# A change to a kernel

A Trainium2 kernel in Tile. Each change is traced through the code before it is run; then its result is given, and at the end why.

## The reference

~~~python
import numpy as np
import jax
import jax.numpy as jnp
def _softmax(x, axis=-1):
    return jax.nn.softmax(x, axis=axis)
def _gelu(x):
    return jax.nn.gelu(x, approximate=True)
def _silu(x):
    return jax.nn.silu(x)
def _sigmoid(x):
    return jax.nn.sigmoid(x)
def _layernorm(x, axis=-1, eps=1e-05):
    m = jnp.mean(x, axis=axis, keepdims=True)
    v = jnp.var(x, axis=axis, keepdims=True)
    return (x - m) / jnp.sqrt(v + eps)
def _scatter_add(tgt, idx, src, axis=0):
    return tgt.at[idx].add(src)
def _segment_sum(src, seg, n):
    return jax.ops.segment_sum(src, seg, n)
kernel_name = 'mk_adaln_d1_jaxref_r4_bd6188'
def setup_inputs(seed: int=0):
    np.random.seed(seed)
    _w = jnp.asarray
    def _L0_attn_setup():
        import jax, jax.numpy as jnp
        import numpy as np
        D_MODEL = 256
        N_HEADS = 16
        SEQ_LEN = 512
        BATCH = 4
        D_HEAD = D_MODEL // N_HEADS
        key = jax.random.key(seed)
        ks = jax.random.split(key, 5)
        s = 1.0 / np.sqrt(D_MODEL)
        x = jax.random.normal(ks[0], (BATCH, SEQ_LEN, D_MODEL), dtype=jnp.float32)
        W_qkv = jax.random.uniform(ks[1], (3 * D_MODEL, D_MODEL), jnp.float32, -s, s)
        b_qkv = jax.random.uniform(ks[2], (3 * D_MODEL,), jnp.float32, -s, s)
        W_o = jax.random.uniform(ks[3], (D_MODEL, D_MODEL), jnp.float32, -s, s)
        b_o = jax.random.uniform(ks[4], (D_MODEL,), jnp.float32, -s, s)
        return {'x': x, 'W_qkv': W_qkv, 'b_qkv': b_qkv, 'W_o': W_o, 'b_o': b_o}
    _L0_attn_in = _L0_attn_setup()
    def _L0_ffn_setup():
        import jax, jax.numpy as jnp
        import numpy as np
        D_MODEL, D_FF, N_EXPERTS, TOP_K = (256, 512, 8, 2)
        B, S = (2, 512)
        key = jax.random.key(seed)
        k1, k2, k3, k4 = jax.random.split(key, 4)
        scale = 0.02
        return {'x': jax.random.normal(k1, (B, S, D_MODEL), dtype=jnp.float32), 'gate_w': jax.random.normal(k2, (D_MODEL, N_EXPERTS), dtype=jnp.float32) * scale, 'w1': jax.random.normal(k3, (N_EXPERTS, D_MODEL, D_FF), dtype=jnp.float32) * scale, 'w2': jax.random.normal(k4, (N_EXPERTS, D_FF, D_MODEL), dtype=jnp.float32) * scale}
    _L0_ffn_in = _L0_ffn_setup()
    _L0_c = _w((lambda *s: np.random.randn(*s).astype(np.float32) * 0.05)(4, 256))
    _L0_wmod = _w((lambda *s: np.random.randn(*s).astype(np.float32) * 0.05)(256, 6 * 256) * 256 ** (-0.5))
    _d = {'L0_attn_x': _L0_attn_in['x'], 'L0_attn_W_qkv': _L0_attn_in['W_qkv'], 'L0_attn_b_qkv': _L0_attn_in['b_qkv'], 'L0_attn_W_o': _L0_attn_in['W_o'], 'L0_attn_b_o': _L0_attn_in['b_o'], 'L0_ffn_gate_w': _L0_ffn_in['gate_w'], 'L0_ffn_w1': _L0_ffn_in['w1'], 'L0_ffn_w2': _L0_ffn_in['w2'], 'L0_c': _L0_c, 'L0_wmod': _L0_wmod}
    _x0 = _d['L0_attn_x']
    _d['L0_attn_x'] = jax.random.normal(jax.random.fold_in(jax.random.key(seed), 1), (4, 1024, 256), dtype=_x0.dtype)
    del _x0
    return _d
def reference(L0_attn_x, L0_attn_W_qkv, L0_attn_b_qkv, L0_attn_W_o, L0_attn_b_o, L0_ffn_gate_w, L0_ffn_w1, L0_ffn_w2, L0_c, L0_wmod):
    def _L0_attn_ref(x, W_qkv, b_qkv, W_o, b_o):
        import jax, jax.numpy as jnp
        import numpy as np
        D_MODEL = 256
        N_HEADS = 16
        SEQ_LEN = 512
        BATCH = 4
        D_HEAD = D_MODEL // N_HEADS
        b, t, d = x.shape
        qkv = x @ W_qkv.T + b_qkv
        qkv = qkv.reshape(b, t, 3, N_HEADS, D_HEAD)
        Q, K, V = jnp.moveaxis(qkv, 2, 0)
        Q = Q.transpose(0, 2, 1, 3)
        K = K.transpose(0, 2, 1, 3)
        V = V.transpose(0, 2, 1, 3)
        scores = jnp.einsum('bhqd,bhkd->bhqk', Q, K) / np.sqrt(D_HEAD)
        causal = jnp.triu(jnp.full((t, t), -jnp.inf, dtype=scores.dtype), k=1)
        attn = jax.nn.softmax(scores + causal, axis=-1)
        O = jnp.einsum('bhqk,bhkd->bhqd', attn, V)
        O = O.transpose(0, 2, 1, 3).reshape(b, t, d)
        return O @ W_o.T + b_o
    def _L0_ffn_ref(x, gate_w, w1, w2):
        import jax, jax.numpy as jnp
        import numpy as np
        D_MODEL, D_FF, N_EXPERTS, TOP_K = (256, 512, 8, 2)
        B, S = (2, 512)
        router_logits = jnp.einsum('bsd,de->bse', x, gate_w)
        top_logits, top_idx = jax.lax.top_k(router_logits, TOP_K)
        top_w = jax.nn.softmax(top_logits, axis=-1)
        combine = jnp.sum(jax.nn.one_hot(top_idx, N_EXPERTS, dtype=x.dtype) * top_w[..., None], axis=-2)
        h = jax.nn.silu(jnp.einsum('bsd,edf->ebsf', x, w1))
        y = jnp.einsum('ebsf,efd->ebsd', h, w2)
        out = jnp.einsum('ebsd,bse->bsd', y, combine)
        return out
    x = L0_attn_x
    mod = (_silu(L0_c) @ L0_wmod).reshape(L0_c.shape[0], 6, 1, -1)
    sa, ca, ga, sb, cb, gb = (mod[:, 0], mod[:, 1], mod[:, 2], mod[:, 3], mod[:, 4], mod[:, 5])
    ga = (2 * (ga >= 0) - 1) * jnp.maximum(jnp.abs(ga), 0.25)
    gb = (2 * (gb >= 0) - 1) * jnp.maximum(jnp.abs(gb), 0.25)
    h = _layernorm(x, axis=-1) * (1 + ca) + sa
    x = x + ga * _L0_attn_ref(h, L0_attn_W_qkv, L0_attn_b_qkv, L0_attn_W_o, L0_attn_b_o)
    h = _layernorm(x, axis=-1) * (1 + cb) + sb
    x = x + gb * _L0_ffn_ref(h, L0_ffn_gate_w, L0_ffn_w1, L0_ffn_w2)
    return x
_drawn_inputs = setup_inputs
def setup_inputs(seed=0):
    import zlib
    import numpy as np
    out = dict(_drawn_inputs(seed))
    spreads = {}
    factors = {'L0_attn_W_qkv': 7.467,
     'L0_attn_b_qkv': 8.0,
     'L0_attn_W_o': 5.903,
     'L0_attn_b_o': 21.513,
     'L0_ffn_gate_w': 4.912,
     'L0_ffn_w1': 4.274,
     'L0_ffn_w2': 4.233,
     'L0_c': 3.062,
     'L0_wmod': 3.011}
    for name, (base, spread) in spreads.items():
        noise = np.random.default_rng([zlib.crc32(name.encode()), seed]).standard_normal(out[name].shape)
        drawn = base * np.exp(spread * noise) if base else spread * noise
        out[name] = jnp.asarray(drawn.astype(out[name].dtype))
    for name, factor in factors.items():
        out[name] = (out[name] * factor).astype(out[name].dtype)
    return out
~~~

## The kernel

This version passes the check below. Parts that the changes do not touch are left out, as marked.

~~~python
from collections import deque
from contextlib import ExitStack
import concourse.bass as bass
import concourse.tile as tile
from concourse import mybir
from concourse.masks import make_identity
from concourse._compat import with_exitstack
F32 = mybir.dt.float32
I32 = mybir.dt.int32
BF16 = mybir.dt.bfloat16
AF = mybir.ActivationFunctionType
ALU = mybir.AluOpType
AX = mybir.AxisListType
PSUM = bass.MemoryType.PSUM
DRAM = bass.MemoryType.DRAM
P = 128
D = 256
NDC = D // P
H = 16
DH = D // H
HW = 32
NQD = H * HW // P
E = 8
FF = 512
NFC = FF // P
BLK = 256
RW = D + 3
EPS = 1e-5
MASKED = -(2.0**127)
SCALE = 1.0 / DH**0.5
def layer_norm_pieces(nc, pool, x_b, eps, tag):
    nt = x_b.shape[1]
    mv = pool.tile([P, nt, 2], F32, tag=f"mv{tag}", name=f"mv{tag}")
    rs = pool.tile([P, nt], F32, tag=f"rs{tag}", name=f"rs{tag}")
    def stats(t):
        st = pool.tile([P, 6], F32, tag=f"st{tag}", name=f"st{tag}")
        nc.vector.bn_stats(st, x_b[:, t, :])
        nc.vector.bn_aggr(mv[:, t, :], st)
    def inverse():
        ve = pool.tile([P, nt], F32, tag=f"ve{tag}", name=f"ve{tag}")
        nc.vector.tensor_scalar(ve, mv[:, :, 1], EPS, None, ALU.add)
        nc.scalar.activation(rs, mv[:, :, 1], AF.Sqrt, bias=eps)
        nc.vector.reciprocal(rs, rs)
        nw = pool.tile([P, nt], F32, tag=f"nw{tag}", name=f"nw{tag}")
        nc.vector.tensor_tensor(nw, rs, rs, ALU.mult)
        nc.vector.tensor_tensor(nw, nw, ve, ALU.mult)
        nc.vector.tensor_scalar(nw, nw, -0.5, 1.5, ALU.mult, ALU.add)
        nc.vector.tensor_tensor(rs, rs, nw, ALU.mult)
    return (mv, rs), [lambda t=t: stats(t) for t in range(nt)] + [inverse]
def normalized(nc, pool, x_b, mv, rs, half, tag):
    xn = pool.tile([P, 4, D], F32, tag=f"xn{tag}", name=f"xn{tag}")
    for i in range(4):
        t = 4 * half + i
        nc.vector.tensor_scalar(
            xn[:, i, :], x_b[:, t, :], mv[:, t, 0:1], rs[:, t : t + 1], ALU.subtract, ALU.mult
        )
    return xn
def transposed(nc, ps, xn, dc, ident, out, scale, bias):
    for i in range(4):
        nc.tensor.transpose(ps[:, i * P : (i + 1) * P], xn[:, i, dc * P : (dc + 1) * P], ident)
    nc.scalar.activation(out, ps, AF.Identity, bias=bias, scale=scale)
# ... lines 62 to 79 left out
):
    nc = tc.nc
    B, T, _ = x.shape
    NT = T // P
    NH = T // 512
    NTOK = B * T
    NB = (2 * NTOK - E) // BLK + E
    EARLY = -(-(2 * (NTOK - T) - E * (BLK - 1)) // BLK)
    ROWS = NTOK + BLK
    JUNK = E * ROWS
    const = ctx.enter_context(tc.tile_pool(name="const", bufs=1))
    xpool = ctx.enter_context(tc.tile_pool(name="xpool", bufs=1))
    dram = ctx.enter_context(tc.tile_pool(name="dram", bufs=1, space=DRAM))
    slots = dram.tile([JUNK + BLK, RW], F32, name="slots")
    blank = dram.tile([BLK, RW], F32, name="blank")
    mods = dram.tile([B, 4, D], F32, name="mods")
    def ctile(shape, name, dtype=F32):
        return const.tile(shape, dtype, tag=name, name=name)
    xs = [xpool.tile([P, NT, D], F32, tag=f"x{b}", name=f"x{b}") for b in range(B)]
# ... lines 99 to 128 left out
    before, ones = ctile([P, P], "before"), ctile([P, P], "ones")
# ... lines 130 to 135 left out
    def counted(pattern, name, base=0, channel=0):
        shape = [P, *(n for _, n in pattern)]
        i = ctile(shape, name + "_i", I32)
        nc.gpsimd.iota(i, pattern=pattern, base=base, channel_multiplier=channel)
        f = ctile(shape, name)
        nc.gpsimd.tensor_copy(f, i)
        return i, f
# ... lines 143 to 160 left out
    with tc.tile_pool(name="setup", bufs=1) as sp, tc.tile_pool(name="setup2", bufs=2) as sp2, tc.tile_pool(
        name="setup_ps", bufs=2, space=PSUM
    ) as sps:
        sc = sp.tile([P, NDC, B], F32, name="sc")
        nc.scalar.dma_start(out=sc, in_=cT.rearrange("(c p) b -> p c b", p=P))
        wm = sp.tile([P, NDC, 6 * D], F32, name="wm")
        nc.scalar.dma_start(out=wm, in_=wmod.rearrange("(c p) n -> p c n", p=P))
        for w, w_s in ((wq, wq_s), (wk, wk_s)):
            padded = sp2.tile([P, NDC, H, HW], F32, name="padded")
# ... lines 170 to 172 left out
        ps_m = sps.tile([P, 4, B], F32, name="ps_m")
# ... lines 174 to 181 left out
        rest = sp.tile([B, 4, D], F32, name="rest")
        for n in range(2):
            ps_g = sps.tile([B, 512], F32, name="ps_g")
# ... lines 185 to 190 left out
        rows = sp.tile([B, 4, D], F32, name="rows")
        g = rest[:, 0:4:3, :]
        sg = sp.tile([B, 2, D], F32, name="sg")
        nc.gpsimd.tensor_scalar(sg, g, 0.0, 2.0, ALU.is_ge, ALU.mult)
        nc.vector.scalar_tensor_tensor(g, g, -1.0, g, ALU.mult, ALU.max)
        nc.vector.tensor_scalar(g, g, 0.25, None, ALU.max)
        nc.vector.scalar_tensor_tensor(rows[:, 0:2, :], sg, -1.0, g, ALU.add, ALU.mult)
        nc.gpsimd.tensor_scalar(rows[:, 2, :], rest[:, 2, :], 1.0, None, ALU.add)
        nc.gpsimd.tensor_copy(rows[:, 3, :], rest[:, 1, :])
        nc.scalar.dma_start(out=mods, in_=rows)
    with tc.tile_pool(name="fill", bufs=1) as fp:
        fill = fp.tile([P, BLK // P, RW], F32, name="fill")
# ... lines 203 to 206 left out
        for rows in (blank, slots[JUNK : JUNK + BLK, :]):
            nc.scalar.dma_start(out=rows.rearrange("(p j) d -> p j d", p=P), in_=fill)
    rp = ctx.enter_context(tc.tile_pool(name="rp", bufs=1))
    route = {}
    def tmp(name, shape, dtype=F32):
        return rp.tile(shape, dtype, tag=name, name=name)
    def apart(inst, group, others, reason):
        for o in others:
            tc.declare_no_dep(inst, group=o, reason=reason)
        tc.add_to_no_dep_group(group, inst)
    def in_order(inst):
        tc.keep_in_program_order(inst)
    def route_pieces(b, misc):
        def begin():
            route["md"] = tmp("md", [P, 2, D])
            for k in range(2):
                nc.sync.dma_start(out=route["md"][:, k, :], in_=mods[b, 2 + k, :].partition_broadcast(P))
            route["hr"] = tmp("hr", [P, NT, RW])
            route["lg"] = tmp("lg", [P, NT, E])
            route["ln"], route["ln_pieces"] = layer_norm_pieces(nc, rp, xs[b], eps, "b")
        def ln(*ks):
            for k in ks:
                route["ln_pieces"][k]()
        def row(t):
            mv, rs = route["ln"]
            r = route["hr"][:, t, 0:D]
            in_order(nc.vector.scalar_tensor_tensor(
                r, xs[b][:, t, :], mv[:, t, 0:1], route["md"][:, 0, :], ALU.subtract, ALU.mult
            ))
            nc.vector.scalar_tensor_tensor(r, r, rs[:, t : t + 1], route["md"][:, 1, :], ALU.mult, ALU.add)
        def turned(half, dc):
            if dc == 0:
                route["h2T"] = tmp("h2T", [P, NDC, 512])
            ps = misc()
            for i in range(4):
                nc.tensor.transpose(
                    ps[:, i * P : (i + 1) * P], route["hr"][:, 4 * half + i, dc * P : (dc + 1) * P], ident
                )
            nc.scalar.copy(route["h2T"][:, dc, :], ps)
        def logits(half):
            ps = misc()
            for i in range(4):
                for dc in range(NDC):
                    nc.tensor.matmul(
                        ps[:, i * E : (i + 1) * E], route["h2T"][:, dc, i * P : (i + 1) * P], gw[:, dc, :],
                        start=(dc == 0), stop=(dc == NDC - 1),
                    )
            nc.vector.tensor_copy(
                route["lg"][:, 4 * half : 4 * half + 4, :],
                ps[:, 0 : 4 * E].rearrange("p (i e) -> p i e", e=E),
            )
        def compare():
            lg = route["lg"]
            other = lg.unsqueeze(2).to_broadcast([P, NT, E, E])
            own = lg.unsqueeze(3).to_broadcast([P, NT, E, E])
            route["gt"], route["eq"] = tmp("gt", [P, NT, E, E]), tmp("eq", [P, NT, E, E])
            in_order(nc.vector.tensor_tensor(route["gt"], other, own, ALU.is_gt))
            nc.vector.tensor_tensor(route["eq"], other, own, ALU.is_equal)
        def count():
            gt, eq = route["gt"], route["eq"]
            in_order(nc.vector.tensor_tensor(eq, eq, lower.unsqueeze(1).to_broadcast([P, NT, E, E]), ALU.mult))
            nc.vector.tensor_tensor(gt, gt, eq, ALU.add)
        def ranks():
            route["rank"] = tmp("rank", [P, NT, E])
            in_order(nc.vector.tensor_reduce(route["rank"], route["gt"], AX.X, ALU.add))
            route["sels"], route["tops"] = [None] * 2, [None] * 2
            select(0)
        def select(k):
            route["sels"][k] = s = tmp(f"sel{k}", [P, NT, E])
            in_order(nc.vector.tensor_scalar(s, route["rank"], float(k), None, ALU.is_equal))
            pr = tmp("pr", [P, NT, E])
            nc.vector.tensor_tensor(pr, s, route["lg"], ALU.mult)
            route["tops"][k] = top = tmp(f"top{k}", [P, NT])
            nc.vector.tensor_reduce(top, pr, AX.X, ALU.add)
        def second():
            select(1)
            tops = route["tops"]
            route["ex"] = ex = tmp("ex", [P, NT])
            nc.vector.tensor_tensor(ex, tops[1], tops[0], ALU.subtract)
            nc.scalar.activation(ex, ex, AF.Exp)
        def shares():
            ex, wa = route["ex"], tmp("wa", [P, NT])
            in_order(nc.vector.tensor_scalar(wa, ex, 1.0, None, ALU.add))
            nc.vector.reciprocal(top_w[:, b, 0, :], wa)
            nc.vector.tensor_tensor(top_w[:, b, 1, :], top_w[:, b, 0, :], ex, ALU.mult)
            route["both"] = tmp("both", [P, NT, E])
            nc.vector.tensor_tensor(route["both"], route["sels"][0], route["sels"][1], ALU.add)
        def sums():
            if b > 0:
                in_order(nc.vector.tensor_copy(cumt[:, 0, :], cumt[:, NT, :]))
            for t in range(NT):
                nc.vector.tensor_tensor(cumt[:, t + 1, :], cumt[:, t, :], route["both"][:, t, :], ALU.add)
        def place():
            sels, both = route["sels"], route["both"]
            ps = misc()[:, 0 : NT * E]
# ... lines 302 to 311 left out
            route["slot"], route["sloti"] = slot, tmp("sloti", [P, 2, NT], I32)
        def send(k, t):
            hr, at = route["hr"], route["sloti"][:, k, t : t + 1]
            if t == 0:
                if k == 0:
                    in_order(nc.gpsimd.tensor_copy(hr[:, :, D].bitcast(I32), token[:, b, :]))
                    in_order(nc.gpsimd.tensor_copy(hr[:, :, D + 2], batch[:, b, :]))
                in_order(nc.gpsimd.tensor_copy(hr[:, :, D + 1], top_w[:, b, k, :]))
            in_order(nc.scalar.copy(at, route["slot"][:, k, t : t + 1]))
            sent = nc.gpsimd.indirect_dma_start(
                out=slots, out_offset=bass.IndirectOffsetOnAxis(ap=at, axis=0), in_=hr[:, t, :], in_offset=None,
            ).ins
            reason = "no two tokens have the same slot, and none has a slot of an earlier full block or a blank"
            if b < B - 1:
                apart(sent, "sent", ("sent",), reason)
            else:
                apart(sent, "last", ("sent", "last", "early", "blanks"), reason)
        work = [
            (begin,), (ln, 0, 1), (ln, 2, 3), (ln, 4, 5), (ln, 6, 7), (ln, NT),
            (row, 0), (row, 1), (row, 2), (row, 3), (row, 4, turned, 0, 0), (row, 5, turned, 0, 1),
            (row, 6, logits, 0), (row, 7), (turned, 1, 0), (turned, 1, 1), (logits, 1), (compare,),
            (count,), (ranks,), (second,), (shares,), (sums,), (place,),
        ]
        return [piece_of(w) for w in work], [lambda k=k, t=t: send(k, t) for k in range(2) for t in range(NT)]
    def piece_of(words):
        calls = []
        for w in words:
            if callable(w):
                calls.append((w, []))
            else:
                calls[-1][1].append(w)
        return lambda: [f(*a) for f, a in calls]
    def counts(misc):
        ps = misc()[:, 0:E]
        nc.tensor.matmul(ps, ones, cumt[:, NT, :], start=True, stop=True)
        count = tmp("count", [P, E])
        nc.vector.tensor_copy(count, ps)
        return count
    def n_blocks(count, least, name):
        n = NTOK // BLK
        first = tmp("first_n", [P, n])
        nc.vector.tensor_scalar(first, steps, float(least), None, ALU.add)
        more = tmp("more", [P, E, n])
        nc.vector.tensor_tensor(
            more, count.unsqueeze(2).to_broadcast([P, E, n]), first.unsqueeze(1).to_broadcast([P, E, n]), ALU.is_ge
        )
        nb = tmp(name, [P, E])
        nc.vector.tensor_reduce(nb, more, AX.X, ALU.add)
        return nb
    def ends_of(nb):
        ends = tmp("ends", [P, E, E])
        nc.vector.tensor_tensor(ends, nb.unsqueeze(1).to_broadcast([P, E, E]), upto, ALU.mult)
        end = tmp("end", [P, E])
        nc.vector.tensor_reduce(end, ends, AX.X, ALU.add)
        return end
    def fill_table(table, nb, end, skip):
# ... lines 368 to 377 left out
        nc.vector.tensor_tensor(width, width, nb, ALU.add)
        nc.vector.tensor_tensor(past, past, width.unsqueeze(1).to_broadcast([P, n, E]), ALU.mult)
        nc.vector.tensor_reduce(first, past, AX.X, ALU.add)
        nc.vector.scalar_tensor_tensor(first, blocks[:, 0:n], skip[:, 0:1], first, ALU.add, ALU.subtract)
        nc.vector.tensor_scalar(first, first, float(BLK), None, ALU.mult)
        nc.vector.tensor_scalar(live, expert, float(E), None, ALU.is_lt)
        nc.vector.tensor_tensor(first, first, live, ALU.mult)
        nc.vector.scalar_tensor_tensor(first, expert, float(ROWS), first, ALU.mult, ALU.add)
        nc.vector.tensor_scalar(expert, expert, float(E - 1), None, ALU.min)
        nc.vector.tensor_copy(table[:, 0, :], expert)
        nc.vector.tensor_copy(table[:, 1, :], first)
    def early_pieces(misc):
        def ends():
            route["full"] = n_blocks(counts(misc), BLK, "full")
            route["end"] = ends_of(route["full"])
        def table():
            nc.vector.memset(taken, 0.0)
            fill_table(tables[0], route["full"], route["end"], taken)
        def rest():
            ahead = tmp("ahead", [P, E])
            nc.vector.tensor_tensor(ahead, route["end"], route["full"], ALU.subtract)
            nc.vector.tensor_scalar(ahead, ahead, -1.0, float(EARLY), ALU.mult, ALU.add)
            nc.vector.tensor_scalar(ahead, ahead, 0.0, None, ALU.max)
            nc.vector.tensor_tensor(taken[:, 0:E], ahead, route["full"], ALU.min)
            nc.vector.tensor_copy(taken[:, E : E + 1], taken[:, E - 1 : E])
        return [ends, table, rest]
    def late_table(misc):
        route["count"] = count = counts(misc)
        at = tmp("blanks", [P, E])
        nc.vector.tensor_tensor(at, count, ebase, ALU.add)
        nc.vector.tensor_copy(blank_at, at)
        nb = n_blocks(count, 1, "part")
        nc.vector.tensor_tensor(nb, nb, taken[:, 0:E], ALU.subtract)
        fill_table(tables[1], nb, ends_of(nb), taken)
    def blanks(first):
        for e in (first, first + 1):
            r = nc.values_load(
                blank_at[0:1, e : e + 1], engines=[mybir.EngineType.SP], min_val=e * ROWS,
                max_val=e * ROWS + NTOK, skip_runtime_bounds_check_because="counts are made on the chip",
            )
            filled = nc.sync.dma_start(out=slots[bass.ds(r, BLK), :], in_=blank).ins
            apart(filled, "blanks", ("sent", "last", "early", "blanks"), "blanks lie behind the tokens")
    NJ = BLK // P
    gb = xs[0][:, 0:B, :]
    def number(i, k, top, engine):
        table, at = (tables[0], i) if i < EARLY else (tables[1], i - EARLY)
        return nc.values_load(
            table[0:1, k, at : at + 1], engines=[engine], min_val=0, max_val=top,
            skip_runtime_bounds_check_because="the table is made on the chip",
        )
    def fetch_rows(i, xb):
        r = number(i, 1, JUNK, mybir.EngineType.SP)
        got = nc.sync.dma_start(
            out=xb, in_=slots[bass.ds(r, BLK), :].rearrange("(p j) d -> p j d", j=NJ)
        ).ins
        if i < EARLY:
            apart(got, "early", ("last", "blanks"), "a full block has no later tokens and no blanks")
    def load_weights(i, wa, wb):
        e = number(i, 0, E - 1, mybir.EngineType.SP)
        nc.sync.dma_start(out=wa, in_=w1[bass.ds(e, 1)].rearrange("a (c p) f -> p (a c) f", p=P))
        nc.sync.dma_start(out=wb, in_=w2[bass.ds(e, 1)].rearrange("a (c p) d -> p (a c) d", p=P))
        return wa, wb
    def gates_of(xb, share, gs):
        nc.vector.tensor_tensor(
            share, batches, xb[:, :, D + 2 : D + 3].to_broadcast([P, NJ, B]), ALU.is_equal
        )
        nc.vector.tensor_tensor(share, share, xb[:, :, D + 1 : D + 2].to_broadcast([P, NJ, B]), ALU.mult)
        for j in range(NJ):
            nc.vector.tensor_scalar(gs[:, j, :], gb[:, 0, :], share[:, j, 0:1], None, ALU.mult)
            for b in range(1, B):
                nc.vector.scalar_tensor_tensor(
                    gs[:, j, :], gb[:, b, :], share[:, j, b : b + 1], gs[:, j, :], ALU.mult, ALU.add
                )
        return gs
    def turned(xb, ps, xt):
        for dc in range(NDC):
            for j in range(NJ):
                nc.tensor.transpose(ps[:, dc, j * P : (j + 1) * P], xb[:, j, dc * P : (dc + 1) * P], ident)
        nc.vector.tensor_copy(xt, ps)
        return xt
    def hidden(xt, w, bank, hs):
        for f2 in range(NFC // 2):
            ps = bank()
            for k in range(2):
                fc = 2 * f2 + k
                for dc in range(NDC):
                    nc.tensor.matmul(
                        ps[:, k, :], w[:, dc, fc * P : (fc + 1) * P], xt[:, dc, :],
                        start=(dc == 0), stop=(dc == NDC - 1),
                    )
            nc.scalar.activation(hs[:, 2 * f2 : 2 * f2 + 2, :], ps, AF.Silu)
        return hs
# ... lines 470 to 484 left out
    FIRST = 2
    with ExitStack() as actx:
        def pool(name, bufs, **kw):
            return actx.enter_context(tc.tile_pool(name=name, bufs=bufs, **kw))
# ... lines 489 to 498 left out
        dnp = actx.enter_context(tc.tile_pool(name="dnp", bufs=3, space=DRAM))
        ps_sc = pool("ps_sc", 7, space=PSUM)
        ps_av = pool("ps_av", 1, space=PSUM)
        def atile(shape, name):
            return apool.tile(shape, F32, tag=name, name=name)
        def load(ap_in, shape, name, eng=nc.sync):
            t = atile(shape, name)
            eng.dma_start(out=t, in_=ap_in)
            return t
# ... lines 508 to 518 left out
        wo_s = atile([P, 2, D], "wo_s")
# ... lines 520 to 522 left out
        bo_s = load(wo[DH : DH + 1, :].to_broadcast([P, D]), [P, D], "bo_s")
        nc.sync.dma_start(out=gw, in_=gate_w.rearrange("(c p) e -> p c e", p=P))
        NU = B * NQD
# ... lines 526 to 539 left out
        zrows = dnp.tile([4, T], F32, tag="zrows", name="zrows")
        nc.sync.dma_start(out=zrows, in_=qTs[0][0:4, :])
        st = {}
        def bank(name):
            return ps_sc.tile([P, 512], F32, tag="sc", name=name)
        def misc():
            return bank("ps_mi")
        def ln_pieces(b):
            def begin():
                st["ln", b], pieces = layer_norm_pieces(nc, small, xs[b], eps, "a")
                for f in pieces:
                    f()
                st["hT", b] = htp.tile([P, NDC, T], F32, tag="hT", name="hT")
            def piece(half, dc):
                def run():
                    if dc == 0:
                        st["xn", b] = normalized(nc, xnp, xs[b], *st["ln", b], half, "a")
                    transposed(
                        nc, misc(), st["xn", b], dc, ident,
                        st["hT", b][:, dc, half * 512 : (half + 1) * 512],
                        scale1[:, dc, b : b + 1], modT[:, dc, b : b + 1],
                    )
                return run
# ... lines 563 to 565 left out
            def piece(t):
                def run():
                    ps = misc()
                    for dc in range(NDC):
                        nc.tensor.matmul(
                            ps[:, 0:D], st["hT", b][:, dc, t * P : (t + 1) * P], wv_s[:, dc, :],
                            start=(dc == 0), stop=(dc == NDC - 1),
                        )
                    nc.vector.tensor_tensor(
                        vaug[b % 2][:, t, :, 0:DH],
                        ps[:, 0:D].rearrange("p (h d) -> p h d", d=DH),
                        bv_s.rearrange("p (h d) -> p h d", d=DH),
                        ALU.add,
                    )
                return run
            return [piece(t) for t in range(NT)]
        def qk_pieces(b, c):
            def piece(which, part):
                def run():
                    if part == 0:
                        st[which, b, c] = qkc.tile([P, T], F32, tag=which, name=which)
                    w = wq_s if which == "qc" else wk_s
                    cols = slice(part * 256, (part + 1) * 256)
                    ps = misc()[:, 0:256]
                    for dc in range(NDC):
                        nc.tensor.matmul(
                            ps, w[:, dc, c * P : (c + 1) * P], st["hT", b][:, dc, cols],
                            start=(dc == 0), stop=(dc == NDC - 1),
                        )
                    bias, scale = (bq_s, SCALE) if which == "qc" else (bk_s, 1.0)
                    nc.scalar.activation(
                        st[which, b, c][:, cols], ps, AF.Identity, bias=bias[:, c : c + 1], scale=scale
                    )
                return run
            return [piece(w, part) for part in range(T // 256) for w in ("qc", "kc")]
        def spread(u):
            def run():
                b, qd = divmod(u, NQD)
                nc.sync.dma_start(out=qTs[u % 3][DH : P : HW, :], in_=zrows)
                for src, dst in ((st["qc", b, qd // 2], qTs[u % 3]), (st["kc", b, qd // 2], kTs[u % 3])):
                    for j in range(4):
                        r = 64 * (qd % 2) + DH * j
                        nc.sync.dma_start(out=dst[HW * j : HW * j + DH, :], in_=src[r : r + DH, :])
            return run
# ... lines 610 to 612 left out
        def m_step(u, i, j):
# ... lines 614 to 623 left out
            if not last:
                if ("mf", u) not in st:
                    st["mf", u] = mxp.tile([P, 4, 4], F32, tag="mf", name="mf")
                nc.vector.tensor_reduce(st["mf", u][:, j, qt - 4 : qt - 3], ps, AX.X, ALU.max)
                return
            if ("mx", u, half) not in st:
                st["mx", u, half] = mxp.tile([P, 4, 4], F32, tag="mx", name="mx")
# ... lines 631 to 635 left out
        def max_rows(u, half):
            def run():
                ps = misc()[0:16, 0:P]
                nc.tensor.transpose(ps, st["mx", u, half].rearrange("p j i -> p (j i)"), ident)
                rows = mxp.tile([16, P], F32, tag="rows", name="rows")
                nc.scalar.copy(rows, ps)
                nc.sync.dma_start(
                    out=qTs[u % 3][DH : P : HW, half * 512 : (half + 1) * 512], in_=rows
                )
            return run
        s_steps = [(qb, kt) for qb in range(NH) for kt in range(4 * qb + 4)]
        def s_step(u, i, j):
            qb, kt = s_steps[i]
            r0 = max(0, kt - 4 * qb) * P
            n = 512 - r0
            ps = bank("ps_s")
            r = HW * j
            nc.tensor.matmul(
                ps[:, 0:n], kTs[u % 3][r : r + HW, kt * P : (kt + 1) * P],
                qTs[u % 3][r : r + HW, qb * 512 + r0 : (qb + 1) * 512], start=True, stop=kt < 4 * qb,
            )
            return ps
        def weigh(i, scores):
            qb, kt = s_steps[i]
            n = 512 - max(0, kt - 4 * qb) * P
            if kt >= 4 * qb:
                for ps in scores:
                    nc.tensor.matmul(ps[:, 0:P], qmask, unit, start=False, stop=True)
            return [exponential(ps, n) for ps in scores]
        def exponential(ps, n):
            pt = pp.tile([P, 512], F32, tag="pt", name="pt")
            nc.scalar.activation(pt[:, 0:n], ps[:, 0:n], AF.Exp)
            return pt
        def av_step(u, i, pts):
# ... lines 670 to 672 left out
            if kt == 0:
                st["av"] = ps_av.tile([P, 512], F32, tag="av", name="av")
# ... lines 675 to 683 left out
            ot = nrm.tile([P, 512], F32, tag="ot", name="ot")
            nc.scalar.copy(ot, av)
            if ("oc", b, qd // 2) not in st:
                st["oc", b, qd // 2] = ocp.tile([P, T], F32, tag="oc", name="oc")
            oc = st["oc", b, qd // 2]
            at = 64 * (qd % 2)
            sums = nrm.tile([P, 16], F32, tag="sums", name="sums")
# ... lines 691 to 694 left out
            def invert():
                in_order(nc.vector.reciprocal(sums, sums))
                inv = dnp.tile([4, 512], F32, tag="inv", name="inv")
                nc.sync.dma_start(out=inv.rearrange("j (c i) -> (j c) i", i=16), in_=sums)
                rec = nrm.tile([P, 512], F32, tag="rec", name="rec")
                nc.sync.dma_start(
                    out=rec[at : at + 64, :], in_=inv.unsqueeze(1).to_broadcast([4, DH, 512])
                )
                st["rec", u, qb] = rec
            def divide():
                rec = st.pop(("rec", u, qb))
                nc.gpsimd.tensor_tensor(
                    oc[at : at + 64, cols], oc[at : at + 64, cols], rec[at : at + 64, :], ALU.mult
                )
            return [invert, divide]
        def gate_pieces(b):
            def begin():
                st["ga"] = ga = wgp.tile([P, D], F32, tag="ga", name="ga")
                nc.sync.dma_start(out=ga, in_=mods[b, 0, :].partition_broadcast(P))
                st["wg", b] = wgp.tile([P, 2, D], F32, tag="wg", name="wg")
            def weigh():
                ga = st["ga"]
                in_order(nc.gpsimd.tensor_tensor(
                    st["wg", b], wo_s, ga.unsqueeze(1).to_broadcast([P, 2, D]), ALU.mult
                ))
                nc.gpsimd.tensor_tensor(ga, bo_s, ga, ALU.mult)
            def add(t):
                in_order(nc.gpsimd.tensor_tensor(xs[b][:, t, :], xs[b][:, t, :], st["ga"], ALU.add))
            return [begin, weigh] + [lambda t=t: add(t) for t in range(NT)]
        def wo_pieces(b):
            def piece(t):
                def run():
                    ps = misc()
                    for c in range(2):
                        nc.tensor.matmul(
                            ps[:, 0:D], st["oc", b, c][:, t * P : (t + 1) * P], st["wg", b][:, c, :],
                            start=(c == 0), stop=(c == 1),
                        )
                    nc.vector.tensor_tensor(xs[b][:, t, :], xs[b][:, t, :], ps[:, 0:D], ALU.add)
                    if t % 4 == 3:
                        at = slice(t - 3, t + 1)
                        begun = nc.sync.dma_start(out=out_view[b, :, at, :], in_=xs[b][:, at, :]).ins
                        if b < B - 1:
                            apart(begun, "begun", ("begun",), "each token is written once")
                        else:
                            others = "begun", "begun last", *(f"block{i}" for i in range(FIRST))
                            apart(begun, "begun last", others, "the first blocks have no tokens of the last batch")
                return run
            return [piece(t) for t in range(NT)]
# ... lines 744 to 753 left out
        def first_pieces():
            def load(i):
                w = xs[1 + i].rearrange("p t d -> p (t d)")
                kc = qkc.tile([P, T], F32, tag="kc", name="kc")
                xb = kc[:, 0 : NJ * RW].rearrange("p (j d) -> p j d", d=RW)
                fetch_rows(i, xb)
                half = NDC * FF
                wa, wb = load_weights(
                    i, w[:, 0:half].rearrange("p (c f) -> p c f", f=FF),
                    w[:, half : 2 * half].rearrange("p (c d) -> p c d", d=D),
                )
                first[i].update(xb=xb, wa=wa, wb=wb)
            def prepare(i):
                if i == 0:
                    h = st["first hs"] = htp.tile([P, NDC, T], F32, tag="hT", name="hT")
                    for k in range(FIRST):
                        first[k]["hs"] = h[:, k, :].rearrange("p (c n) -> p c n", n=BLK)
                    for name in ("xt", "y"):
                        qc = qkc.tile([P, T], F32, tag="qc", name="qc")
                        for k in range(FIRST):
                            first[k][name] = qc[:, 512 * k : 512 * (k + 1)].rearrange("p (a n) -> p a n", n=BLK)
                f = first[i]
                share = mxp.tile([P, 4, 4], F32, tag="mf", name="mf")[:, 0:NJ, 0:B]
                gs = xs[0][:, B + NJ * i : B + NJ * (i + 1), :]
                f["xt"] = turned(f["xb"], misc().rearrange("p (c n) -> p c n", n=BLK), f["xt"])
                f["gs"] = gates_of(f["xb"], share, gs)
            def loads():
                for i in range(FIRST):
                    load(i)
            return [*early_pieces(misc), loads, lambda: None] + [lambda i=i: prepare(i) for i in range(FIRST)]
        def first_hidden(i):
            f = first[i]
            hidden(f["xt"], f["wa"], lambda: misc().rearrange("p (c n) -> p c n", n=BLK), f["hs"])
        def first_answer(i):
            f = first[i]
            ps = misc().rearrange("p (j d) -> p j d", d=D)
            answered(i, f["xb"], f["hs"], f["wb"], f["gs"], ps, f["y"])
        todo = deque([max_rows(0, 1)])
        soon = deque()
        gates, choices, sends = deque(), deque(), deque()
        pending = None
        step = 0
        def finish(av):
            for k, f in enumerate(av_step(*av)):
                soon.append((step + 3 + 2 * k, f))
        for u in range(NU):
            b, qd = divmod(u, NQD)
            if u + 2 < NU:
                spread(u + 2)()
            if qd == 0 and b + 1 < B:
                st["rest"] = ln_pieces(b + 1) + qk_pieces(b + 1, 0), v_pieces(b + 1) + qk_pieces(b + 1, 1)
            if b + 1 < B:
                one, two = st["rest"]
                todo.extend((one[:10], one[10:], two[:10], two[10:])[qd])
            if qd == 1 and 0 < b < B - 1:
                todo.extend(wo_pieces(b - 1))
            if qd == 2 and b < B - 1:
                gates.extend(gate_pieces(b))
            if u == NU - 2:
                for k in range(B):
                    nc.sync.dma_start(out=gb[:, k, :], in_=mods[k, 1, :].partition_broadcast(P))
            if qd == 2 and 0 < b < B - 1:
                choices, sends = map(deque, route_pieces(b - 1, misc))
            for i in range(len(s_steps)):
                if (b, qd, i) == (B - 1, 0, 7):
                    todo.extend(wo_pieces(b - 1))
                if (b, qd, i) == (B - 1, 1, 2):
                    choices, sends = map(deque, route_pieces(b - 1, misc))
                    ends, table, rest, *loads = first_pieces()
                    for k, f in enumerate((ends, table, rest)):
                        sends[k] = lambda f=f, send=sends[k]: (send(), f())
                    sends.extend(loads)
                if (b, qd, i) == (B - 1, 1, 4):
                    gates.extend(gate_pieces(b))
                pts, scores = [], []
                for j in range(4):
                    scores.append(s_step(u, i, j))
                    if u + 1 < NU:
                        m_step(u + 1, i, (j + 2) % 4)
                    if j % 2:
                        pts.extend(weigh(i, scores[j - 1 :]))
                    if j == 1 and pending is not None:
                        finish(pending)
                if u + 1 < NU and m_steps[i] == (4, 0):
                    todo.appendleft(max_rows(u + 1, 0))
                pending = u, i, pts
                while soon and soon[0][0] <= step:
                    soon.popleft()[1]()
                if todo:
                    todo.popleft()()
                if gates:
                    gates.popleft()()
                sending = not choices
                for _ in range(2 if qd == NQD - 1 or b == B - 1 else 1):
                    if choices:
                        choices.popleft()()
                if sends and sending:
                    sends.popleft()()
                step += 1
            while b + 1 < B and len(todo) > 1:
                todo.popleft()()
            if u + 1 < NU:
                todo.appendleft(max_rows(u + 1, 1))
        finish(pending)
        late = wo_pieces(B - 1)
# ... lines 859 to 869 left out
    with ExitStack() as ectx:
        def pool(name, bufs, **kw):
            return ectx.enter_context(tc.tile_pool(name=name, bufs=bufs, **kw))
        AHEAD = 3
        LOADED = FIRST + E
# ... lines 875 to 884 left out
        w1_s = kept.tile([P, E, NDC, FF], F32, name="w1_s")
        w2_s = kept.tile([P, E, NFC, D], F32, name="w2_s")
        def misc():
            return ps_x.tile([P, 512], F32, tag="x", name="ps_r")
        def fetch(i):
            xb = xbp.tile([P, NJ, RW], F32, tag="xb", name="xb")
            fetch_rows(i, xb)
            if i < LOADED:
                return xb, *load_weights(i, *weights())
            return xb, lambda: number(i, 0, E - 1, mybir.EngineType.Activation), None
        def weights():
            wa = wp.tile([P, NDC, FF], F32, tag="wa", name="wa")
            return wa, wp.tile([P, NFC, D], F32, tag="wb", name="wb")
        def copied(number):
            e = number()
            wa, wb = weights()
            nc.scalar.copy(wa, w1_s[:, bass.ds(e, 1)].rearrange("p a c f -> p (a c) f"))
            nc.scalar.copy(wb, w2_s[:, bass.ds(e, 1)].rearrange("p a c d -> p (a c) d"))
            return wa, wb
        choices, sends = route_pieces(B - 1, misc)
        sends = deque(choices + sends + [lambda: late_table(misc)])
        sends.extend(lambda e=e: blanks(e) for e in range(0, E, 2))
        def send_on():
            if sends:
                sends.popleft()()
        fetched = deque(fetch(i) for i in range(FIRST, FIRST + AHEAD))
        ready, last = None, None
        for i in range(FIRST, NB + 2):
            if i == EARLY - AHEAD:
                while sends:
                    sends.popleft()()
            if i < NB:
                xb, wa, wb = fetched.popleft()
                if i >= LOADED:
                    wa, wb = copied(wa)
                xt = turned(
                    xb, ps_x.tile([P, NDC, BLK], F32, tag="x", name="ps_x"),
                    xtp.tile([P, NDC, BLK], F32, tag="xt", name="xt"),
                )
                gs = gates_of(
                    xb, gp.tile([P, NJ, B], F32, tag="share", name="share"),
                    gp.tile([P, NJ, D], F32, tag="gs", name="gs"),
# ... lines 927 to 935 left out
            if ready is not None and i <= NB:
                xt1, xb1, wa1, wb1, gs1 = ready
                hs = hidden(
                    xt1, wa1, lambda: ps_h.tile([P, 2, BLK], F32, tag="h", name="ps_h"),
                    hp.tile([P, NFC, BLK], F32, tag="hs", name="hs"),
                )
            send_on()
            if last is not None:
                answered(
                    *last, ps_y.tile([P, NJ, D], F32, tag="y", name="ps_y"),
                    yp.tile([P, NJ, D], F32, tag="y", name="y"),
                )
            if i < FIRST + 4:
                send_on()
            last = (i, xb1, hs, wb1, gs1) if ready is not None and i <= NB else None
            ready = new
def kernel(**inputs):
    import numpy as np
    import concourse.bacc as bacc
    from concourse.bass_utils import run_bass_kernel_spmd
    a = {k[3:]: np.asarray(v) for k, v in inputs.items()}
    def by_head(m):
        padded = np.zeros((H, HW, m.shape[1]), m.dtype)
        padded[:, :DH] = m.reshape(H, DH, -1)
        return padded
    w_qkv, b_qkv = a["attn_W_qkv"], a["attn_b_qkv"][:, None]
    bk = by_head(b_qkv[D : 2 * D])
    bk[:, DH] = 1.0
    wo = by_head(np.ascontiguousarray(a["attn_W_o"].T))
    wo[0, DH] = a["attn_b_o"]
    laid = {
        "x": a["attn_x"],
        "wq": by_head(w_qkv[:D]).reshape(H * HW, D).T,
        "wk": by_head(w_qkv[D : 2 * D]).reshape(H * HW, D).T,
        "wv": w_qkv[2 * D :].T,
        "bq": by_head(b_qkv[:D]).reshape(NQD, P).T,
        "bk": bk.reshape(NQD, P).T,
        "bv": a["attn_b_qkv"][2 * D :],
        "wo": wo.reshape(H * HW, D),
        "cT": a["c"].T,
        "wmod": a["wmod"],
        "gate_w": a["ffn_gate_w"],
        "w1": a["ffn_w1"],
        "w2": a["ffn_w2"],
    }
    nc = bacc.Bacc("TRN2", target_bir_lowering=False, num_devices=1)
    arrays, args = {}, []
    for name, v in laid.items():
        v = np.ascontiguousarray(v)
        arrays[f"in_{name}_dram"] = v
        args.append(
            nc.dram_tensor(f"in_{name}_dram", v.shape, mybir.dt.from_np(v.dtype), kind="ExternalInput").ap()
        )
    args.append(nc.dram_tensor("out_0_dram", laid["x"].shape, F32, kind="ExternalOutput").ap())
    with tile.TileContext(nc) as tc:
        adaln_block_kernel(tc, *args)
    r = run_bass_kernel_spmd(nc, [arrays], core_ids=[0])
    return r.results[0]["out_0_dram"]
~~~

## The check

Each version is built for the chip and then run in the instruction-level simulator with its race detector on. The run must end, and the outputs must be finite and agree with the reference within bounds. A version can fail by a data race, a semaphore race, a deadlock, NaN or inf, wrong values, a read of memory that it has not written, or a refusal by the build. The simulator fills memory that was never written with NaN and refuses most reads of bytes that still belong to an earlier tile. Tile gives a tile its slot at its first write; tiles of one tag take their slots in the order in which the code first writes them, while other ready work may be reordered; a deadlock over slots is found when the kernel is built. The race detector takes semaphore waits and drains, with what follows from them, as order. Queue order serves between TensorE's matmuls and transposes, except in the row-tile case below; on another engine it does not order a compute instruction's write after an earlier compute instruction's read, whatever the distance. It also counts as data races, when nothing orders them, two engines on one PSUM bank and 32-partition quadrant, reads included; two matmuls from different row tiles of one tiling mode into one bank and quadrant; and two Pool instructions in which different Q7 cores both read or both write the same 16 partitions, the cores being counted from each operand's start partition. A wait on an engine's compute instruction covers its earlier compute instructions. Most reads of SBUF or PSUM bytes last written under another tensor's name are refused, padding included.

## Change 1, to the kernel above

~~~diff
--- before.py
+++ after.py
@@ -207,7 +207,6 @@
         for rows in (blank, slots[JUNK : JUNK + BLK, :]):
             nc.scalar.dma_start(out=rows.rearrange("(p j) d -> p j d", p=P), in_=fill)
     rp = ctx.enter_context(tc.tile_pool(name="rp", bufs=1))
-    route = {}
     def tmp(name, shape, dtype=F32):
         return rp.tile(shape, dtype, tag=name, name=name)
     def apart(inst, group, others, reason):
@@ -217,17 +216,18 @@
     def in_order(inst):
         tc.keep_in_program_order(inst)
     def route_pieces(b, misc):
+        route = {}
         def begin():
             route["md"] = tmp("md", [P, 2, D])
             for k in range(2):
                 nc.sync.dma_start(out=route["md"][:, k, :], in_=mods[b, 2 + k, :].partition_broadcast(P))
-            route["hr"] = tmp("hr", [P, NT, RW])
-            route["lg"] = tmp("lg", [P, NT, E])
             route["ln"], route["ln_pieces"] = layer_norm_pieces(nc, rp, xs[b], eps, "b")
         def ln(*ks):
             for k in ks:
                 route["ln_pieces"][k]()
         def row(t):
+            if t == 0:
+                route["hr"], route["lg"] = tmp("hr", [P, NT, RW]), tmp("lg", [P, NT, E])
             mv, rs = route["ln"]
             r = route["hr"][:, t, 0:D]
             in_order(nc.vector.scalar_tensor_tensor(
@@ -327,12 +327,12 @@
             else:
                 apart(sent, "last", ("sent", "last", "early", "blanks"), reason)
         work = [
-            (begin,), (ln, 0, 1), (ln, 2, 3), (ln, 4, 5), (ln, 6, 7), (ln, NT),
+            (begin, ln, 0, 1), (ln, 2, 3), (ln, 4, 5), (ln, 6, 7), (ln, NT),
             (row, 0), (row, 1), (row, 2), (row, 3), (row, 4, turned, 0, 0), (row, 5, turned, 0, 1),
             (row, 6, logits, 0), (row, 7), (turned, 1, 0), (turned, 1, 1), (logits, 1), (compare,),
-            (count,), (ranks,), (second,), (shares,), (sums,), (place,),
+            (count,), (ranks,), (second,), (shares,), (sums,), (place, send, 0, 0),
         ]
-        return [piece_of(w) for w in work], [lambda k=k, t=t: send(k, t) for k in range(2) for t in range(NT)]
+        return [piece_of(w) for w in work], [lambda k=k, t=t: send(k, t) for k in range(2) for t in range(NT) if (k, t) != (0, 0)]
     def piece_of(words):
         calls = []
         for w in words:
@@ -387,6 +387,7 @@
         nc.vector.tensor_copy(table[:, 0, :], expert)
         nc.vector.tensor_copy(table[:, 1, :], first)
     def early_pieces(misc):
+        route = {}
         def ends():
             route["full"] = n_blocks(counts(misc), BLK, "full")
             route["end"] = ends_of(route["full"])
@@ -402,7 +403,7 @@
             nc.vector.tensor_copy(taken[:, E : E + 1], taken[:, E - 1 : E])
         return [ends, table, rest]
     def late_table(misc):
-        route["count"] = count = counts(misc)
+        count = counts(misc)
         at = tmp("blanks", [P, E])
         nc.vector.tensor_tensor(at, count, ebase, ALU.add)
         nc.vector.tensor_copy(blank_at, at)
@@ -708,19 +709,19 @@
                 )
             return [invert, divide]
         def gate_pieces(b):
-            def begin():
+            def load():
                 st["ga"] = ga = wgp.tile([P, D], F32, tag="ga", name="ga")
                 nc.sync.dma_start(out=ga, in_=mods[b, 0, :].partition_broadcast(P))
+            def gate_bias():
+                in_order(nc.vector.tensor_tensor(st["ga"], bo_s, st["ga"], ALU.mult))
+            def add(t):
+                in_order(nc.vector.tensor_tensor(xs[b][:, t, :], xs[b][:, t, :], st["ga"], ALU.add))
+            def weigh():
                 st["wg", b] = wgp.tile([P, 2, D], F32, tag="wg", name="wg")
-            def weigh():
-                ga = st["ga"]
-                in_order(nc.gpsimd.tensor_tensor(
-                    st["wg", b], wo_s, ga.unsqueeze(1).to_broadcast([P, 2, D]), ALU.mult
-                ))
-                nc.gpsimd.tensor_tensor(ga, bo_s, ga, ALU.mult)
-            def add(t):
-                in_order(nc.gpsimd.tensor_tensor(xs[b][:, t, :], xs[b][:, t, :], st["ga"], ALU.add))
-            return [begin, weigh] + [lambda t=t: add(t) for t in range(NT)]
+                nc.gpsimd.tensor_tensor(
+                    st["wg", b], wo_s, st["ga"].unsqueeze(1).to_broadcast([P, 2, D]), ALU.mult
+                )
+            return [load, gate_bias] + [lambda t=t: add(t) for t in range(NT)], [load, weigh]
         def wo_pieces(b):
             def piece(t):
                 def run():
@@ -807,8 +808,11 @@
                 todo.extend((one[:10], one[10:], two[:10], two[10:])[qd])
             if qd == 1 and 0 < b < B - 1:
                 todo.extend(wo_pieces(b - 1))
+            if qd == 0:
+                biases, weights = gate_pieces(b)
+                gates.extend(biases)
             if qd == 2 and b < B - 1:
-                gates.extend(gate_pieces(b))
+                gates.extend(weights)
             if u == NU - 2:
                 for k in range(B):
                     nc.sync.dma_start(out=gb[:, k, :], in_=mods[k, 1, :].partition_broadcast(P))
@@ -817,14 +821,16 @@
             for i in range(len(s_steps)):
                 if (b, qd, i) == (B - 1, 0, 7):
                     todo.extend(wo_pieces(b - 1))
+                if (b, qd, i) == (B - 1, 0, 8):
+                    choices, last = map(deque, route_pieces(b - 1, misc))
                 if (b, qd, i) == (B - 1, 1, 2):
-                    choices, sends = map(deque, route_pieces(b - 1, misc))
+                    sends = last
                     ends, table, rest, *loads = first_pieces()
                     for k, f in enumerate((ends, table, rest)):
                         sends[k] = lambda f=f, send=sends[k]: (send(), f())
                     sends.extend(loads)
                 if (b, qd, i) == (B - 1, 1, 4):
-                    gates.extend(gate_pieces(b))
+                    gates.extend(weights)
                 pts, scores = [], []
                 for j in range(4):
                     scores.append(s_step(u, i, j))
@@ -843,9 +849,10 @@
                     todo.popleft()()
                 if gates:
                     gates.popleft()()
-                sending = not choices
-                for _ in range(2 if qd == NQD - 1 or b == B - 1 else 1):
-                    if choices:
+                early = (b, qd) == (B - 1, 0)
+                sending = early or not choices
+                for _ in range(2 - i % 2 if b == B - 1 and qd > 0 else 1):
+                    if choices and not (early and len(choices) < 19):
                         choices.popleft()()
                 if sends and sending:
                     sends.popleft()()
@@ -902,7 +909,8 @@
             nc.scalar.copy(wb, w2_s[:, bass.ds(e, 1)].rearrange("p a c d -> p (a c) d"))
             return wa, wb
         choices, sends = route_pieces(B - 1, misc)
-        sends = deque(choices + sends + [lambda: late_table(misc)])
+        pairs = [(choices[k], choices[k + 1]) for k in range(0, len(choices) - 1, 2)] + [choices[-1:]]
+        sends = deque([lambda fs=fs: [f() for f in fs] for fs in pairs] + sends + [lambda: late_table(misc)])
         sends.extend(lambda e=e: blanks(e) for e in range(0, E, 2))
         def send_on():
             if sends:
@@ -945,8 +953,7 @@
                     *last, ps_y.tile([P, NJ, D], F32, tag="y", name="ps_y"),
                     yp.tile([P, NJ, D], F32, tag="y", name="y"),
                 )
-            if i < FIRST + 4:
-                send_on()
+            send_on()
             last = (i, xb1, hs, wb1, gs1) if ready is not None and i <= NB else None
             ready = new
 def kernel(**inputs):
~~~

### Trace

1. The hunks, in order.
- `route = {}` moves from shared to local in `route_pieces` and in `early_pieces`; `late_table` drops its entry.
- `begin` loses `hr` and `lg`; `row(0)` now makes them (pool `rp`, bufs=1).
- `work`: `begin` joins `ln 0, 1`, and `place` is followed by `send(0, 0)`. The sends list drops (0, 0).
- `gate_pieces` splits into biases (load, `gate_bias`, 8 adds, now on VectorE) and weights (load, `weigh`). Tags `ga` and `wg`; buffer `xs[b]`.
- Main loop: biases join at `qd == 0`, weights at `qd == 2` or at (3,1,4).
- Route 2 is made at (3,0,8), and its sends replace `sends` at (3,1,2).
- The rates of `choices` and `sends` change (`early`, `sending`, the range).
- Second phase: choices run in pairs, and the third `send_on` becomes unconditional.

2. Constants: B=4, T=1024, NT=8, NQD=4, NU=16. `s_steps` has 4+8=12 entries, so i runs 0..11. `work` now has 5+6+6+6=23 pieces. The sends list has 16-1=15 entries: k=0 with t=1..7, then k=1 with t=0..7.

3. Shared names. Does any reader of `route` lose its writer?
- `ends`, `table` and `rest` use only `full` and `end`, written by `ends` in the same closure.
- `send` reads `hr`, `sloti` and `slot`, and its own route's pieces write them.
- `logits(0)` writes `route["lg"]`, which `row(0)` made six pieces earlier.
- `late_table` uses its local `count`.

Every printed name resolves. Parts of `place` are left out, but its `slot` and `sloti` are stored in the same local dictionary.

4. `piece_of` on `(begin, ln, 0, 1)` gives calls `begin()` and `ln(0, 1)`. On `(place, send, 0, 0)` it gives `place()` and `send(0, 0)`, which does the `t == 0` copies into `hr`. Later sends with k=0 need those copies, and they come afterwards. At (3,1,2), `sends[0..2]` are wrapped with `ends`, `table` and `rest`; 15 entries are enough for that.

5. Gates. Biases for b are queued at `qd == 0`: ten entries, one per step, i=0..9. `add` writes `xs[b]` on VectorE. Could the attention layer norm of batch b still have to read the old `xs[b]`? For b>0 its pieces enter `todo` during batch b-1, and `while b + 1 < B and len(todo) > 1` leaves at most one entry. Any survivor would come from `two[10:]`, a query/key piece that reads `hT`, not `xs`. So the adds follow the layer norm's reads in code order. For b=0 the layer-norm issue lies in unprinted lines; no guess is made. All operands of the new VectorE operations are SBUF tensors on 128 partitions starting at 0, so they share a quadrant as the Trainium skill's VectorE page asks. `weigh` reads an `st["ga"]` reloaded just before it, so it is not multiplied by `bo_s`.

6. Route 2 against `wo_pieces(2)`. Does each `stats(t)` follow the addition to `xs[2][:, t, :]`? At (3,0,7), `todo.extend(wo_pieces(b - 1))` adds eight pieces. `todo` pops once per step, so t=0 runs no earlier than i=7, t=1 than i=8, t=2 than i=9, t=3 than i=10 and t=4 than i=11. A `max_rows` put in front can only delay them.

The new choices begin at i=8, one per step, after the `todo` pop: i=8 takes stats 0 and 1, i=9 takes 2 and 3, i=10 takes 4 and 5, i=11 takes 6 and 7. The guard `len(choices) < 19` sees 23, 22, 21, 20 and blocks none.

At i=9, `stats(3)` reads `xs[2][:, 3, :]`, while the addition `nc.vector.tensor_tensor(xs[b][:, t, :], xs[b][:, t, :], ps[:, 0:D], ALU.add)` for t=3 comes at i=10 or later. Tile keeps the written order between a read and a later write, so no race arises. The statistics for t=3, 5, 6 and 7 (and t=4, whose piece is at i=11 against stats at i=10) lack the attention term. `row` later subtracts that stale mean from the updated row and applies the stale scale. With W_o scaled by 5.9 and the gate at least 0.25, the missing term is not small against x. That makes finite wrong numbers in batch 2.

7. Old sends against the replacement. Route 1 is made at (2,2) before its loop. For b=2 the range gives 1 per step: 12 choices in qd=2, then 11 in qd=3 at i=0..10. At i=10, `sending = early or not choices` is evaluated while one choice remains, so it is False. At i=11 it is True: one send, (0,1).

In (3,0), `early` is True for all twelve steps: twelve more sends. The total is 13 of 15, and (1,6) and (1,7) remain.

At (3,1,0), `early` is False and `choices` holds 23-4=19 entries, so `sending` is False; two choices run. At (3,1,1), 17 entries remain, so it is False again. At (3,1,2), `sends = last` discards the old deque with (1,6) and (1,7) in it.

8. Is there another place that sends them? The only consumer is `sends.popleft()()`, and the second phase builds a new deque. So 256 second choices of batch 1 are never scattered. The unchanged range of the earlier code gave two choices per step in qd=3, which left time for all of them; the cut to one removes six steps.

9. Route 0 for comparison: one send at (1,3,11), then `choices` is empty throughout (2,0) and (2,1), giving 24 steps for 14 sends. Nothing is lost there.

10. What reads the missing rows? `sums` has already added `both` for those tokens to `cumt`, so `counts` includes them and their slots lie below the count. `slots` is one DRAM tile with bufs=1. Printed writers are the sends, the `JUNK` fill and `blanks`, whose rows start at the count. No printed writer reaches the 256 slots.

`fetch_rows` reads every block below the counts: `slots[bass.ds(r, BLK), :]`, in `early` blocks or late ones. The missing rows hold the NaN fill. `turned` transposes `xb` into the PSUM tile and copies that to `xt`, which `hidden` reads. `gates_of` also multiplies by `xb[:, :, D + 1]`. The token column holds a NaN bit pattern too, but `answered`, which uses it, comes after the transposes, and its body is partly left out.

11. Second phase. Pairs: 23 choices give 11 pairs from k=0..20 and the single `choices[-1:]`, so none is lost. The loop's `while sends` at `EARLY - AHEAD` drains the rest. EARLY is ceil((6144-2040)/256)=17, so this happens at i=14. This place holds.

12. Weighing. Two faults stand on printed lines and hold on every schedule: stale statistics for batch 2 (finite) and two lost scatters for batch 1 (never-written rows). The second puts NaN into the expert path as soon as a block with a missing row is fetched and transposed, before any output comparison could show the first. A fetch of unwritten DRAM could be reported as the read itself, but filled memory shows itself as NaN. The forecast is a failure by NaN, with an unwritten read as the near alternative and wrong values behind both.

Verdict before the run: it produces NaN or inf (chance of passing: 3 in 100).

### Result

The version produced NaN or inf.

~~~text
NonfiniteError: slots_63 has 7252 nan elements, 10.9375%
~~~

## Trying a fix

Step 7 found it: `sends = last` drops (1,6) and (1,7). 7252 is 28 rows of RW=259 and 10.9375% is 28 of BLK=256 rows, matching one fetched block of `slots_63`. Step 6's stale statistics are mended too.

~~~diff
--- before.py
+++ after.py
@@ -846,15 +846,17 @@
                 while soon and soon[0][0] <= step:
                     soon.popleft()[1]()
-                if todo:
-                    todo.popleft()()
+                early = (b, qd) == (B - 1, 0)
+                for _ in range(2 if early and i >= 7 else 1):
+                    if todo:
+                        todo.popleft()()
                 if gates:
                     gates.popleft()()
-                early = (b, qd) == (B - 1, 0)
                 sending = early or not choices
                 for _ in range(2 - i % 2 if b == B - 1 and qd > 0 else 1):
                     if choices and not (early and len(choices) < 19):
                         choices.popleft()()
-                if sends and sending:
-                    sends.popleft()()
+                for _ in range(2 if early else 1):
+                    if sends and sending:
+                        sends.popleft()()
                 step += 1
             while b + 1 < B and len(todo) > 1:
~~~

The 14 remaining sends finish at (3,0,6), before `row(0)` writes the next `hr` at (3,1,0). Two `todo` entries per step from i=7 put the eight additions ahead of their statistics, even if one `max_rows` comes between. The 19 later sends fit 23 steps. The added PSUM tiles are used one at a time. Left-out lines and the moved bias additions remain the risk, a modest one. Chance of passing: 86 in 100.

The patched version passed the check.

The pass confirms that (1,6) and (1,7) are now sent, with batch 2's numbers within bounds; the patched version was not run on a chip. The patch cures both faults and keeps the early start of route 2. It gives up the one-per-step spacing of batch 1's sends in (3,0) and of batch 2's additions from (3,0,7). The `todo` hunk was not run alone, so its need rests on the printed lines and is not shown by a run.

## Why change 1 failed

The deciding rule is the code's own queue arithmetic: when the only name of a queue is bound to another, the entries still in it never run unless they are carried over. Before the change, two choices per step in (2,3) ended at i=5. Six sends followed there and twelve steps in (3,0) held the other ten, long before the new `sends` at (3,1,2). The NaN fill is the checker's.

For the statistics the rule is Tile's: it keeps the written order of a read and a later write, so a read written too early gets the old value without a race. Route 2 formerly began at (3,1,2), with each of its statistics behind the addition to the same slice.

A chip (not run) would also be harmed by the lost sends: the scatters are absent from the program, so the experts would read leftover DRAM.

The trace in hindsight. Step 7 decided it, and step 10 traced the lost rows to `fetch_rows`.

One false count, in step 8: "removes six steps". At two choices per step sends begin at (2,3,6), at one per step at (2,3,11), so five sending steps are lost.

The result settles step 12's doubt over how unwritten DRAM appears: the NaN is reported on `slots`, not after a transpose.

Step 6's second fault stands on the printed lines, but the run stopped before showing it. The patched version lacks it: two `todo` pops per step from (3,0,7) put each addition ahead of its `stats`. The place of `max_rows` in `m_steps` is left out; one delayed pop still fits. Step 5 left batch 0's layer norm open for unprinted lines.

To carry over. When a change alters how many pieces of a queue run per step, count the steps up to each place where the queue is reassigned, and check that it is empty there or that what is left is carried over. Compare the step of each reader with that of the writer it shares a buffer with in another queue.
